# A change to a kernel

A Trainium2 kernel in raw Bass. Each change is traced through the code before it is run; then its result is given, and at the end why.

## The kernel

This version passes the check below. Parts that the changes do not touch are left out, as marked.

~~~python
from contextlib import ExitStack
import concourse.bass as bass
from concourse import mybir
ALU = mybir.AluOpType
ACT = mybir.ActivationFunctionType
AX = mybir.AxisListType
F32 = mybir.dt.float32
BF16 = mybir.dt.bfloat16
P = 128
EPS = 1e-6
MASKED = -1e30
LOWEST = -3e38
def decoder_block_kernel(
    nc, x, ctx_in, w_qkv, w_self_out, w_q, w_kv, w_cross_out, w1, b1, w2, b2,
    ln1_s, ln1_b, ln2_s, ln2_b, ln3_s, ln3_b, out,
):
    B, L, D = x.shape
    LX = ctx_in.shape[1]
    F = w1.shape[1]
    H, DK = 16, 16
    SCALE = float(DK) ** -0.5
    KC = D // P
    FC = F // P
    HF = 512
    TT = HF // P
    NV = DK + 1
    KPX = LX // 2
    NPART = 3
    Q_PARTS, K_PARTS = (0, 0, 0, 1, 1, 2), (0, 1, 2, 0, 1, 0)
    NPROD = len(Q_PARTS)
    KROWS = NPROD * DK
    SROWS = KROWS + NPART
    def dram(name, shape, dt):
        return nc.dram_tensor(name, shape, dt, kind="Internal").ap()
    q_parts = dram("q_parts", (2 * B, NPART, P, L), BF16)
    k_parts = dram("k_parts", (2 * B, NPART, P, L), BF16)
    v_aug = dram("v_aug", (B, L, H * NV), F32)
    qx_parts = dram("qx_parts", (2 * B, NPART, P, L), BF16)
    kx_parts = dram("kx_parts", (2 * B, NPART, P, LX), BF16)
    vx_aug = dram("vx_aug", (B, LX, H * NV), F32)
    self_ctx = dram("self_ctx", (2 * B, P, L), F32)
    cross_ctx = dram("cross_ctx", (2 * B, P, L), F32)
    x1_dram = dram("x1_dram", (B, L, D), F32)
    max_rows = dram("max_rows", (2, NPART, 32, P), BF16)
    def one(ap, i):
        return ap[bass.ds(i, 1)]
    def tokens(ap, b, hf):
        return one(ap, b).rearrange("b (h t p) d -> p (b h) t d", p=P, t=TT)[:, hf]
    with ExitStack() as ctx:
        def sb(name, shape, dt=F32):
            return ctx.enter_context(nc.sbuf_tensor(name, shape, dt))
        def sem(name):
            return ctx.enter_context(nc.semaphore(name))
        bank = ctx.enter_context(nc.psum_tensor("bank", [P, 8, HF], F32))
# ... lines 55 to 75 left out
        VCOLS = (L // P) * 8 * NV + 32 - NV
# ... lines 77 to 79 left out
        nx = nx_mem[:, 0:2 * TT * D].rearrange("p (h t d) -> p h t d", h=2, t=TT)
        nxT = sb("nxT", [P, 2, KC, HF])
        cT = vst_mem[:, 0:2 * KC * HF].rearrange("p (h k t) -> p h k t", h=2, k=KC)
        stats = sb("stats", [P, 2, TT, 6])
        mv = sb("mv", [P, 2, TT, 2])
        veps = sb("veps", [P, 2, TT])
        rstd = sb("rstd", [P, 2, TT])
        parts = sb("parts", [P, 4, NPART, HF], BF16)
        vst = vst_mem[:, :].rearrange("p (a t h e) -> p a t h e", a=2, t=TT, h=H)
        cx = sb("cx", [KPX, 2, D])
        cxT = sb("cxT", [P, KC, LX])
        partsx = sb("partsx", [P, KC, NPART, LX], BF16)
        restx = sb("restx", [P, KC, LX])
        vstx = sb("vstx", [KPX, 2, H, NV])
        q_st = [sb(f"q_st{w}", [SROWS, 4, L], BF16) for w in range(4)]
        k_st = [sb(f"k_st{w}", [SROWS, 4, L], BF16) for w in range(4)]
        v_cur = [nx_mem[:, VCOLS * c:VCOLS * (c + 1)] for c in range(2)]
        NPT = 16
        probs = sb("probs", [P, NPT, HF])
        mx = sb("mx", [P, 2, 2, 32])
        mxc = sb("mxc", [P, 2, 32])
        nm = sb("nm", [32, 2, NPART, P], BF16)
        nmf = sb("nmf", [32, P])
        nmr = sb("nmr", [32, P])
        o_mem = [out_mem[:, 2 * HF * i:2 * HF * i + 2 * HF] for i in range(3)]
        oT = o_mem[0].rearrange("p (h c d) -> p h c d", h=2, d=32)
        oN = o_mem[1].rearrange("p (h c d) -> p h c d", h=2, d=32)
        oC = o_mem[2].rearrange("p (h t) -> p h t", h=2)
        rest = probs[:, FC:FC + 4, :]
        hT = probs[:, 0:FC, :]
        w_in = sem("w_in")
        w_late = sem("w_late")
        consts_ok = sem("consts_ok")
        pool_const = sem("pool_const")
        ones_ok, k_ones = sem("ones_ok"), sem("k_ones")
        class Dense:
            def __init__(self, n):
                self.x_in = [sem(f"{n}_x_in{i}") for i in range(2)]
                self.o_ready = sem(f"{n}_o_ready")
                self.xn_done = sem(f"{n}_xn_done")
                self.xn_stored = [sem(f"{n}_xn_stored{i}") for i in range(2)]
                self.stat_done, self.stat_seen = sem(f"{n}_stat_done"), sem(f"{n}_stat_seen")
                self.var_ready = sem(f"{n}_var_ready")
                self.eps_done = sem(f"{n}_eps_done")
                self.rstd_ready = sem(f"{n}_rstd_ready")
                self.nx_ready = sem(f"{n}_nx_ready")
                self.tp_ready = sem(f"{n}_tp_ready")
                self.nxT_ready = sem(f"{n}_nxT_ready")
                self.p_ready = sem(f"{n}_p_ready")
                self.hi_ready = sem(f"{n}_hi_ready")
                self.rest_ready = sem(f"{n}_rest_ready")
                self.mid_done = sem(f"{n}_mid_done")
                self.parts_ready = sem(f"{n}_parts_ready")
                self.parts_stored = [sem(f"{n}_parts_stored{i}") for i in range(4)]
        A, C, E = Dense("A"), Dense("C"), Dense("E")
# ... lines 135 to 139 left out
        h_ready, h_evac = sem("h_ready"), sem("h_evac")
        xb_ready = sem("xb_ready")
        f_ready, y_done = sem("f_ready"), sem("y_done")
        y_stored = [sem(f"y_stored{i}") for i in range(2)]
        class Attention:
            def __init__(self, n, causal, kp, nkb, qp, kp_dram, v_dram, out_dram, s_banks, acc, m_banks):
                self.causal, self.kp, self.nkb, self.nk = causal, kp, nkb, kp * nkb
                self.q_dram, self.k_dram, self.v_dram, self.out_dram = qp, kp_dram, v_dram, out_dram
                self.s_banks, self.acc, self.m_banks = s_banks, acc, m_banks
                self.SB, self.MB = len(s_banks), len(m_banks)
                self.steps = []
                for hf in range(2):
                    for kb in range(4 * (hf + 1) if causal else nkb):
                        lo = max(HF * hf, P * kb) if causal else HF * hf
                        self.steps.append((hf, kb, lo, HF * (hf + 1) - lo))
                self.NS = len(self.steps)
                self.tiles = []
                if causal:
                    for qb in range(8):
                        for k0 in range(0, P * (qb + 1), HF):
                            keys = min(P * (qb + 1) - k0, HF)
                            m = min(HF // keys, 4) if keys != 384 else 1
                            self.tiles += [(range(8 * i + qb, 8 * (i + m), 8), k0, keys, k0 // HF) for i in range(0, 4, m)]
                else:
                    m = HF // self.nk
                    self.tiles += [(range(j, min(j + m, 32)), 0, self.nk, 0) for j in range(0, 32, m)]
                self.MT = len(self.tiles)
                whole, upto = sum(x[3] for x in self.steps), 0
                self.beside = []
                for x in self.steps:
                    first, upto = upto * self.MT // whole, upto + x[3]
                    self.beside.append(range(first, upto * self.MT // whole))
                self.M0 = len(self.beside[0])
                self.last = [max(s for s in range(self.NS) if self.steps[s][0] == hf) for hf in range(2)]
                self.diag = [s for s in range(self.NS) if causal and P * self.steps[s][1] >= HF * self.steps[s][0]]
                self.ND = 2 * len(self.diag)
                self.stack_in = [sem(f"{n}_stack_in{w}") for w in range(4)]
                self.v_in = [sem(f"{n}_v_in{c}") for c in range(2)]
                self.m_ready = sem(f"{n}_m_ready")
                self.m_free = sem(f"{n}_m_free")
                self.mxc_ready = sem(f"{n}_mxc_ready")
                self.nm_hi = sem(f"{n}_nm_hi")
                self.nmr_done = sem(f"{n}_nmr_done")
                self.nm_mid = sem(f"{n}_nm_mid")
                self.nm_ready = sem(f"{n}_nm_ready")
                self.rows_out = [sem(f"{n}_rows_out{i}") for i in range(2)]
                self.rows_in = [sem(f"{n}_rows_in{i}") for i in range(2)]
                self.st_ready = sem(f"{n}_st_ready")
                self.exp_done, self.exp_seen = sem(f"{n}_exp_done"), sem(f"{n}_exp_seen")
                self.mask_done = sem(f"{n}_mask_done")
                self.pv_done = sem(f"{n}_pv_done")
                self.acc_free = sem(f"{n}_acc_free")
                self.rs_done = sem(f"{n}_rs_done")
                self.oN_done = sem(f"{n}_oN_done")
                self.oC_ready = [sem(f"{n}_oC_ready{i}") for i in range(2)]
                self.oC_stored = [sem(f"{n}_oC_stored{i}") for i in range(2)]
            def tile_use(self, v, n):
                if isinstance(v, int) and v == 0:
                    return n
                return (self.MT + 1) * v + n - (n < self.M0)
            def turn_use(self, v):
                return (self.MT + 1) * (v + 1) - 1 + self.M0 * (v < 4 * B - 1)
        SA = Attention("S", True, P, L // P, q_parts, k_parts, v_aug, self_ctx, [0, 1, 2], [3, 4], [5, 6, 7])
        XA = Attention("X", False, KPX, 2, qx_parts, kx_parts, vx_aug, cross_ctx, [0, 1, 2, 3], [4, 5], [6, 7])
        LAG = 2
        TAIL = LAG + 1
        PROBS_STEPS = NPT // 4
        def sequence(eng, a, slot):
            per = 4 * a.NS
            for q in range(TAIL):
                slot(q, 0)
            with eng.Fori(0, B - 1) as b:
                for q in range(TAIL, TAIL + per):
                    slot(q, b)
            for q in range(TAIL + (B - 1) * per, B * per + TAIL):
                slot(q, 0)
        block = ctx.enter_context(nc.Block())
        @block.sync
        def _(sp):
            def load_x(ph, src, b, hf):
                sp.dma_start(xt[:, hf], tokens(src, b, hf)).then_inc(ph.x_in[hf], 16)
            def load_ctx(b):
                sp.dma_start(cx[:, :, :], one(ctx_in, b).rearrange("b (k p) d -> p (b k) d", p=KPX)).then_inc(cx_in, 16)
            for s in range(4):
                sp.sem_inc(A.parts_stored[s], 16)
# ... lines 225 to 231 left out
            def store_a(b, more):
# ... lines 233 to 236 left out
                for hf in range(2):
                    for s in range(4):
                        dst = (q_parts, k_parts)[s // 2]
                        sp.wait_ge(A.parts_ready, 10 * b + 4 * hf + s + 1)
                        sp.dma_start(one(dst, 2 * b + s % 2).rearrange("u s p t -> p (u s) t")[:, :, HF * hf:HF * hf + HF],
                                     parts[:, s]).then_inc(A.parts_stored[s], 16)
# ... lines 243 to 248 left out
                for c in range(2):
                    sp.wait_ge(A.parts_ready, 10 * b + 8 + c + 1)
                    sp.dma_start(one(kx_parts, 2 * b + c).rearrange("u s p t -> p (u s) t"),
                                 partsx[:, c]).then_inc(px_stored[c], 16)
# ... lines 253 to 257 left out
            def load_stacks(a, v0, b, sides="qk"):
                w, u = v0 % 4, v0 // 2 + 2 * b
                for s in range(NPROD):
                    for side, st, src, part, n in (("q", q_st, a.q_dram, Q_PARTS[s], L), ("k", k_st, a.k_dram, K_PARTS[s], a.nk)):
                        if side in sides:
                            sp.dma_start(st[w][DK * s:DK * s + DK, :, 0:n],
                                         one(src, u).rearrange("u s (i g d) t -> d (u s) g i t", g=2, d=DK)[:, part, w % 2]
                                         ).then_inc(a.stack_in[w], 16)
            def load_values(a, v0, b):
                c = v0 % 4 // 2
                sp.dma_start(v_cur[c][0:a.kp, 0:a.nkb * 8 * NV].rearrange("p (k e) -> p k e", k=a.nkb),
                             one(a.v_dram, v0 // 4 + b).rearrange("b (k p) (c e) -> p (b k) c e", p=a.kp, c=2)[:, :, c]
                             ).then_inc(a.v_in[c], 16)
            for s in range(4):
                sp.wait_ge(A.parts_stored[s], 16 + 16 * 2)
            for v in range(3):
                load_stacks(SA, v, 0)
            store_a(B - 1, False)
            for s in range(4):
                sp.wait_ge(A.parts_stored[s], 16 + 16 * 2 * B)
            for s in range(2):
                sp.wait_ge(v_stored[s], 16 + 16 * B)
                sp.wait_ge(px_stored[s], 16 + 16 * B)
            sp.wait_ge(vx_stored, 16 + 16 * B)
            def attention(a, then):
                def rows(v0, b):
                    v, par = v0 + 4 * b, v0 % 2
                    sp.wait_ge(a.nm_ready, v + 1)
                    sp.dma_start(max_rows[par].rearrange("s r t -> r s t"), nm[:, par]).then_inc(a.rows_out[par], 16)
                    sp.wait_ge(a.rows_out[par], 16 * (v0 // 2 + 2 * b + 1))
                    sp.dma_start(q_st[v0 % 4][KROWS:SROWS, :, :],
                                 max_rows[par].rearrange("s (i q) t -> s i (q t)", i=4)).then_inc(a.rows_in[par], 16)
                def store(v0, b, hf):
                    u = v0 // 2 + 2 * b
                    sp.wait_ge(a.oC_ready[hf], 1 + u + 1)
                    sp.dma_start(one(a.out_dram, u).rearrange("u p t -> p (u t)")[:, HF * hf:HF * hf + HF],
                                 oC[:, hf]).then_inc(a.oC_stored[hf], 16)
                def window(v0, b):
                    v = v0 + 4 * b
                    if v0 + 1 < 4 * B:
                        rows(v0 + 1, b)
                    if v0 + 3 < 4 * B:
                        sp.wait_ge(a.pv_done, PROBS_STEPS + a.NS * v)
                        load_stacks(a, v0 + 3, b)
                        if v0 % 2 == 0:
                            load_values(a, v0 + 3, b)
                    if v0 % 2:
                        store(v0, b, 0)
                        store(v0, b, 1)
                for hf in range(2):
                    sp.sem_inc(a.oC_stored[hf], 16)
                load_values(a, 1, 0)
                rows(0, 0)
                with sp.Fori(0, B - 1) as b:
                    for w in range(4):
                        window(w, b)
                for hf in range(2):
                    sp.wait_ge(a.oC_stored[hf], 16 + 16 * 2)
                then()
                for w in range(4):
                    window(4 * (B - 1) + w, 0)
                for hf in range(2):
                    sp.wait_ge(a.oC_stored[hf], 16 + 16 * 2 * B)
            def load_dense(ph, src, cdram, b, hf):
                load_x(ph, src, b, hf)
                sp.dma_start(cT[:, hf], cdram[bass.ds(2 * b, 2)].rearrange("c p t -> p c t")[:, :, HF * hf:HF * hf + HF]
                             ).then_inc(ph.x_in[hf], 16)
            def first_c():
                for hf in range(2):
                    load_dense(C, x, self_ctx, 0, hf)
# ... lines 328 to 333 left out
            def sums_c(b, hf, more):
                sp.wait_ge(C.xn_done, 2 + 2 * (2 * b + hf) + 2)
                sp.dma_start(tokens(x1_dram, b, hf), xn[:, hf]).then_inc(C.xn_stored[hf], 16)
                if more:
                    load_dense(C, x, self_ctx, b + 1, hf)
            def parts_c(b, hf):
                for c in range(2):
                    sp.wait_ge(C.parts_ready, 2 * (2 * b + hf) + c + 1)
                    sp.dma_start(one(qx_parts, 2 * b + c).rearrange("u s p t -> p (u s) t")[:, :, HF * hf:HF * hf + HF],
                                 parts[:, c]).then_inc(C.parts_stored[c], 16)
# ... lines 344 to 361 left out
            def first_e():
                for hf in range(2):
                    load_dense(E, x1_dram, cross_ctx, 0, hf)
# ... lines 365 to 367 left out
            def store_e(b, more):
                for hf in range(2):
                    n = 2 * b + hf
                    sp.wait_ge(y_done, 2 + 2 * n + 2)
                    sp.dma_start(tokens(out, b, hf), xn[:, hf]).then_inc(y_stored[hf], 16)
                    if more:
                        load_dense(E, x1_dram, cross_ctx, b + 1, hf)
# ... lines 375 to 380 left out
        def _(pe):
            def transposes(ph, n, hf, b0):
                pe.wait_ge(ph.nx_ready, n + 1)
                for k in range(KC):
                    for t in range(TT):
                        last = pe.transpose(bank[:, b0 + k, P * t:P * t + P], nx[:, hf, t, P * k:P * k + P], ident[:, :])
                    last.then_inc(ph.tp_ready, 1)
            def project(dst, w, cols, src):
                for k in range(KC):
                    last = pe.matmul(dst, w[:, k, cols], src[:, k, :], start=(k == 0), stop=(k == KC - 1))
                return last
            pe.wait_ge(w_in, 16 * 9)
            pe.wait_ge(consts_ok, 3)
            def values_a(b, hf, i):
                pe.wait_ge(v_evac, 2 + 5 * b + ((0, -1), (1, 2))[hf][i])
                for t in range(2 * i, 2 * i + 2):
                    for k in range(KC):
                        last = pe.matmul(bank[:, 6 + i, D * (t % 2):D * (t % 2) + D], nxT[:, hf, k, P * t:P * t + P],
                                         wqkv_sb[:, k, 2 * D:3 * D], start=(k == 0), stop=(k == KC - 1))
                last.then_inc(v_ready, 1)
            def dense_a(b, more):
                for hf in range(2):
                    n = 2 * b + hf
                    pe.wait_ge(A.nxT_ready, 2 * n + 2)
                    for s in range(4):
                        before = 10 * b + s if hf else 10 * b - 10 + (8 if s < 2 else 4) + s
                        pe.wait_ge(A.rest_ready, 10 + before + 1)
                        project(bank[:, 2 + s], wqkv_sb, slice(P * s, P * s + P), nxT[:, hf]).then_inc(A.p_ready, 1)
                    if hf == 0:
                        pe.wait_ge(cx_in, 16 * b + 16)
                        for k in range(KC):
                            for kb in range(2):
                                last = pe.transpose(bank[:, 0, LX * k + KPX * kb:LX * k + KPX * kb + KPX],
                                                    cx[:, kb, P * k:P * k + P], ident[0:KPX, 0:KPX])
                        last.then_inc(ctp_ready, 1)
                    values_a(b, hf, 0)
                    if hf == 0:
                        pe.wait_ge(cxT_ready, b + 1)
                    if hf == 0 or more:
                        transposes(A, n + 1, 1 - hf, 0)
                    values_a(b, hf, 1)
                for c in range(2):
                    pe.wait_ge(A.rest_ready, 10 + 10 * b + 4 + c + 1)
                    project(bank[:, 2 + c, 0:LX], wkv_sb, slice(P * c, P * c + P), cxT).then_inc(A.p_ready, 1)
                pe.wait_ge(v_evac, 2 + 5 * b + 3)
                for kb in range(2):
                    for k in range(KC):
                        last = pe.matmul(bank[0:KPX, 6, D * kb:D * kb + D], cxT[:, k, KPX * kb:KPX * kb + KPX],
                                         wkv_sb[:, k, D:2 * D], start=(k == 0), stop=(k == KC - 1))
                last.then_inc(v_ready, 1)
            transposes(A, 0, 0, 0)
            with pe.Fori(0, B - 1) as b:
                dense_a(b, True)
            dense_a(B - 1, False)
            def attention(a):
                pe.sem_inc(a.pv_done, PROBS_STEPS)
                def max_tile(v0, b, n):
                    v, w = v0 + 4 * b, v0 % 4
                    blocks, k0, keys, _ = a.tiles[n]
                    use, m = a.tile_use(v, n), a.m_banks[a.tile_use(v0, n) % a.MB]
                    if n == 0:
                        pe.wait_ge(a.stack_in[w], 16 * 2 * NPROD * (v0 // 4 + b + 1))
                    if v0 or n >= a.MB:
                        pe.wait_ge(a.m_free, use - a.MB + 1)
                    for j, (i, qb) in enumerate(divmod(x, 8) for x in blocks):
                        masked = a.causal and k0 + keys == P * (qb + 1)
                        last = pe.matmul(bank[:, m, keys * j:keys * j + keys], q_st[w][0:KROWS, i, P * qb:P * qb + P],
                                         k_st[w][0:KROWS, i, k0:k0 + keys], start=True, stop=not masked)
                        if masked:
                            last = pe.matmul(bank[:, m, keys * j + keys - P:keys * j + keys], ident_bf[:, :], causal_bf[:, :],
                                             start=False, stop=True)
                    last.then_inc(a.m_ready, 1)
                def turn(v0, b):
                    v, par = v0 + 4 * b, v0 % 2
                    use, m = a.turn_use(v0) + 4 * b * (a.MT + 1), a.m_banks[a.turn_use(v0) % a.MB]
                    if a.causal:
                        pe.wait_ge(a.mxc_ready, v + 1)
                    pe.wait_ge(a.m_free, use - (min(a.M0, a.MB - 1) if v0 < 4 * B - 1 else 0))
                    src = mxc[:, par] if a.causal else mx[:, par, 0]
                    pe.transpose(bank[0:32, m, 0:P], src, ident[:, :]).then_inc(a.m_ready, 1)
                def scores(v0, b, s, i):
                    v, w = v0 + 4 * b, v0 % 4
                    hf, kb, lo, n = a.steps[s]
                    m = a.s_banks[(4 * (a.NS * v0 + s) + i) % a.SB]
                    if s == 0 and i == 0:
                        pe.wait_ge(a.rows_in[v0 % 2], 16 * (v0 // 2 + 2 * b + 1))
                    pe.wait_ge(a.exp_done, 4 * (a.NS * v + s) + i + 1)
                    pe.matmul(bank[0:a.kp, m, 0:n], k_st[w][:, i, a.kp * kb:a.kp * kb + a.kp],
                              q_st[w][:, i, lo:lo + n], start=True, stop=True).then_inc(a.st_ready, 1)
                def weigh(v0, b, s):
                    v, w = v0 + 4 * b, v0 % 4
                    hf, kb, lo, n = a.steps[s]
                    if s == 0 and w % 2 == 0:
                        pe.wait_ge(a.v_in[w // 2], 16 * (v0 // 4 + b + 1))
                    if kb == 0:
                        pe.wait_ge(a.acc_free, 2 + 2 * v + hf - 1)
                    if s in a.diag:
                        pe.wait_ge(a.mask_done, a.ND * v + 2 * a.diag.index(s) + 2)
                    else:
                        pe.wait_ge(a.exp_done, a.SB + 4 * (a.NS * v + s) + 4)
                    for i in range(4):
                        pt = (4 * (a.NS * v0 + s) + i) % NPT
                        col = 8 * NV * kb + NV * (2 * i + w % 2)
                        last = pe.matmul(bank[32 * i:32 * i + 32, a.acc[hf], lo - HF * hf:lo - HF * hf + n],
                                         v_cur[w // 2][0:a.kp, col:col + 32],
                                         probs[0:a.kp, pt, 0:n], start=(kb == 0), stop=(s == a.last[hf]))
                    last.then_inc(a.pv_done, 1)
                def slot(q, b):
                    v0, s = q // a.NS, q % a.NS
                    some = list(a.beside[s]) if v0 + 2 < 4 * B else []
                    for i in range(4):
                        if v0 < 4 * B:
                            scores(v0, b, s, i)
                        for n in some[len(some) * i // 4:len(some) * (i + 1) // 4]:
                            max_tile(v0 + 2, b, n)
                        if i == 1 and 0 <= q - LAG < 4 * B * a.NS:
                            weigh((q - LAG) // a.NS, b, (q - LAG) % a.NS)
                    if s == 0 and v0 + 1 < 4 * B:
                        turn(v0 + 1, b)
                for v in range(2):
                    for n in range(a.MT):
                        max_tile(v, 0, n)
                        if v and n == a.M0 - 1:
                            turn(0, 0)
                sequence(pe, a, slot)
            pe.wait_ge(v_evac, 2 + 5 * B)
            pe.wait_ge(A.rest_ready, 10 + 10 * B)
            pe.wait_ge(ones_ok, 4)
            pe.wait_ge(k_ones, 1)
            attention(SA)
            def out_project(ph, w, b, hf):
                n = 2 * b + hf
                pe.wait_ge(ph.x_in[hf], 32 * b + 32)
                for i in range(2):
                    pe.wait_ge(ph.xn_done, 2 + 2 * n + i - 1)
                    for t in range(2 * i, 2 * i + 2):
                        for k in range(KC):
                            last = pe.matmul(bank[:, i, D * (t % 2):D * (t % 2) + D], cT[:, hf, k, P * t:P * t + P], w[:, k, :],
                                             start=(k == 0), stop=(k == KC - 1))
                    last.then_inc(ph.o_ready, 1)
            def dense_c(b, more):
                for hf in range(2):
                    n = 2 * b + hf
                    transposes(C, n, hf, 2)
                    if more:
                        out_project(C, wso_sb, b + 1, hf)
                    pe.wait_ge(C.nxT_ready, 2 * n + 2)
                    for c in range(2):
                        pe.wait_ge(C.rest_ready, 2 + 2 * n + c - 1)
                        project(bank[:, 4 + c], wq_sb, slice(P * c, P * c + P), nxT[:, hf]).then_inc(C.p_ready, 1)
            pe.wait_ge(SA.acc_free, 2 + 2 * 4 * B)
            pe.wait_ge(SA.exp_done, SA.SB + 4 * 4 * B * SA.NS)
            pe.wait_ge(w_late, 16 * 6)
            out_project(C, wso_sb, 0, 0)
# ... lines 535 to 540 left out
            def dense_e(b, more):
                for hf in range(2):
                    n = 2 * b + hf
                    pe.wait_ge(E.nxT_ready, 2 * n + 2)
                    for f in range(FC):
                        pe.wait_ge(h_evac, 2 + FC * n + f - 1)
                        project(bank[:, 4 + f % 2], w1_sb, slice(P * f, P * f + P), nxT[:, hf]).then_inc(h_ready, 1)
                    if hf == 0:
                        out_project(E, wco_sb, b, 1)
                    elif more:
                        out_project(E, wco_sb, b + 1, 0)
                    pe.wait_ge(h_evac, 2 + FC * n + FC)
                    for i in range(2):
                        pe.wait_ge(y_done, 2 + 2 * n + i - 1)
                        for t in range(2 * i, 2 * i + 2):
                            for f in range(FC):
                                last = pe.matmul(bank[:, 6 + i, D * (t % 2):D * (t % 2) + D], hT[:, f, P * t:P * t + P],
                                                 w2_sb[:, f, :], start=(f == 0), stop=(f == FC - 1))
                        last.then_inc(f_ready, 1)
                        if i == 0 and (hf == 0 or more):
                            transposes(E, n + 1, 1 - hf, 2)
            pe.wait_ge(XA.acc_free, 2 + 2 * 4 * B)
            pe.wait_ge(XA.exp_done, XA.SB + 4 * 4 * B * XA.NS)
            out_project(E, wco_sb, 0, 0)
            transposes(E, 0, 0, 2)
# ... lines 566 to 569 left out
        def _(act):
# ... lines 571 to 581 left out
            act.sem_inc(h_evac, 2)
            act.sem_inc(SA.exp_done, SA.SB)
            act.sem_inc(XA.exp_done, XA.SB)
            def scaled(ph, i, n, hf, b0):
                for k in range(KC):
                    act.wait_ge(ph.tp_ready, 2 * n + k + 1)
                    act.activation(nxT[:, hf, k, :], bank[:, b0 + k, :], ACT.Identity, bias=lnb_sb[:, i, k:k + 1],
                                   scale=lns_sb[:, i, k:k + 1]).then_inc(ph.nxT_ready, 1)
            act.wait_ge(w_in, 16 * 9)
            act.wait_ge(ones_ok, 4)
            def high(ph, use, dst, src):
                act.wait_ge(ph.p_ready, use + 1)
                act.copy(dst, src).then_inc(ph.hi_ready, 1)
            def middle(ph, prime, use, dst, src):
                act.wait_ge(ph.rest_ready, prime + use + 1)
                act.copy(dst, src).then_inc(ph.mid_done, 1)
            def values_a(b, hf, i):
                act.wait_ge(v_ready, 5 * b + 2 * hf + i + 1)
                for t in range(2 * i, 2 * i + 2):
                    last = act.copy(vst[:, hf, t, :, 0:DK],
                                    bank[:, 6 + i, D * (t % 2):D * (t % 2) + D].rearrange("p (h d) -> p h d", d=DK))
                last.then_inc(v_evac, 1)
            def dense_a(b, more):
                for hf in range(2):
                    n = 2 * b + hf
                    for s in range(4):
                        act.wait_ge(A.parts_stored[s], 16 * n + 16)
                        high(A, 10 * b + 4 * hf + s, parts[:, s, 0, :], bank[:, 2 + s, :])
                        if s:
                            middle(A, 10, 10 * b + 4 * hf + s - 1, parts[:, s - 1, 1, :], rest[:, s - 1])
                    if hf == 0:
                        act.wait_ge(ctp_ready, b + 1)
                        act.copy(cxT[:, :, :], bank[:, 0, 0:KC * LX].rearrange("p (k t) -> p k t", k=KC)).then_inc(cxT_ready, 1)
                    middle(A, 10, 10 * b + 4 * hf + 3, parts[:, 3, 1, :], rest[:, 3])
                    act.wait_ge(v_stored[hf], 16 * b + 16)
                    values_a(b, hf, 0)
                    if hf == 0 or more:
                        scaled(A, 0, n + 1, 1 - hf, 0)
                    values_a(b, hf, 1)
                for c in range(2):
                    act.wait_ge(px_stored[c], 16 * b + 16)
                    high(A, 10 * b + 8 + c, partsx[:, c, 0, :], bank[:, 2 + c, 0:LX])
                for c in range(2):
                    middle(A, 10, 10 * b + 8 + c, partsx[:, c, 1, :], restx[:, c])
                act.wait_ge(vx_stored, 16 * b + 16)
                act.wait_ge(v_ready, 5 * b + 5)
                for kb in range(2):
                    last = act.copy(vstx[:, kb, :, 0:DK], bank[0:KPX, 6, D * kb:D * kb + D].rearrange("p (h d) -> p h d", d=DK))
                last.then_inc(v_evac, 1)
# ... lines 631 to 634 left out
            def attention(a):
                def slot(q, b):
                    v0, s = q // a.NS, q % a.NS
                    if v0 >= 4 * B:
                        return
                    v = v0 + 4 * b
                    n = a.steps[s][3]
                    step = a.NS * v + s
                    act.wait_ge(a.pv_done, step + 1)
                    for i in range(4):
                        act.wait_ge(a.st_ready, 4 * step + i + 1)
                        use = 4 * (a.NS * v0 + s) + i
                        act.activation(probs[0:a.kp, use % NPT, 0:n], bank[0:a.kp, a.s_banks[use % a.SB], 0:n], ACT.Exp,
                                       scale=SCALE).then_inc(a.exp_done, 1)
                sequence(act, a, slot)
            attention(SA)
            with act.Fori(0, B) as b:
                for hf in range(2):
# ... lines 653 to 657 left out
                    for c in range(2):
                        middle(C, 2, 2 * n + c, parts[:, c, 1, :], rest[:, c])
            attention(XA)
            def dense_e(b, more):
                for hf in range(2):
                    n = 2 * b + hf
                    for f in range(FC):
                        act.wait_ge(h_ready, FC * n + f + 1)
                        act.activation(hT[:, f, :], bank[:, 4 + f % 2, :], ACT.Relu, bias=b1_sb[:, f:f + 1]).then_inc(h_evac, 1)
                    if hf == 0 or more:
                        scaled(E, 2, n + 1, 1 - hf, 2)
            scaled(E, 2, 0, 0, 2)
            with act.Fori(0, B - 1) as b:
                dense_e(b, True)
            dense_e(B - 1, False)
        @block.vector
        def _(dve):
            dve.memset(vst[:, :, :, :, DK:NV].rearrange("p a t h e -> p (a t h) e"), 1.0).then_inc(ones_ok, 1)
            dve.memset(vstx[:, :, :, DK:NV].rearrange("p k h e -> p (k h) e"), 1.0).then_inc(ones_ok, 1)
            dve.memset(mx[:, :, :, :].rearrange("p a b c -> p (a b c)"), LOWEST).then_inc(ones_ok, 1)
            dve.memset(nx_mem[:, 2 * VCOLS - 32 + NV:2 * VCOLS], 0.0).then_inc(ones_ok, 1)
            for ph, k in ((A, 10), (C, 2)):
                dve.sem_inc(ph.rest_ready, k)
            for ph in (C, E):
                dve.sem_inc(ph.xn_done, 2)
            dve.sem_inc(y_done, 2)
            for a in (SA, XA):
                dve.sem_inc(a.acc_free, 2)
                for hf in range(2):
                    dve.sem_inc(a.oC_ready[hf], 1)
# ... lines 688 to 696 left out
            def normalize(ph, src, n, hf):
                dve.wait_ge(ph.rstd_ready, n + 1)
                for t in range(TT):
                    last = dve.tensor_scalar(nx[:, hf, t, :], src[:, hf, t, :], mv[:, hf, t, 0:1], rstd[:, hf, t:t + 1],
                                             ALU.subtract, ALU.mult)
                last.then_inc(ph.nx_ready, 1)
            def split(ph, use, dst, src, hi):
                dve.wait_ge(ph.hi_ready, use + 1)
                dve.tensor_tensor(dst, src, hi, ALU.subtract).then_inc(ph.rest_ready, 1)
            def norm_a(b, hf):
                dve.wait_ge(A.x_in[hf], 16 * b + 16)
                moments(A, xt, 2 * b + hf, hf)
                normalize(A, xt, 2 * b + hf, hf)
            def dense_a(b, more):
                for hf in range(2):
                    for s in range(4):
                        split(A, 10 * b + 4 * hf + s, rest[:, s], bank[:, 2 + s, :], parts[:, s, 0, :])
                    if more:
                        norm_a(b + 1, hf)
                for c in range(2):
                    split(A, 10 * b + 8 + c, restx[:, c], bank[:, 2 + c, 0:LX], partsx[:, c, 0, :])
# ... lines 718 to 722 left out
            def attention(a):
                def max_tile(v0, b, n):
                    v, par = v0 + 4 * b, v0 % 2
                    blocks, _, keys, part = a.tiles[n]
                    use, m = a.tile_use(v, n), a.m_banks[a.tile_use(v0, n) % a.MB]
                    dve.wait_ge(a.m_ready, use + 1)
                    dve.tensor_reduce(mx[:, par, part, blocks.start:blocks[-1] + 1:blocks.step],
                                      bank[:, m, 0:len(blocks) * keys].rearrange("p (q k) -> p q k", k=keys), AX.X, ALU.max
                                      ).then_inc(a.m_free, 1)
                    if a.causal and n == a.MT - 1:
                        dve.wait_ge(a.m_free, use + 1)
                        dve.tensor_tensor(mxc[:, par], mx[:, par, 0], mx[:, par, 1], ALU.max).then_inc(a.mxc_ready, 1)
                def negate(v0, b):
                    v = v0 + 4 * b
                    use, m = a.turn_use(v0) + 4 * b * (a.MT + 1), a.m_banks[a.turn_use(v0) % a.MB]
                    if v0:
                        dve.wait_ge(a.nm_ready, v)
                    dve.wait_ge(a.m_ready, use + 1)
                    dve.tensor_scalar(nmf[:, :], bank[0:32, m, 0:P], -1.0, None, ALU.mult).then_inc(a.m_free, 1)
                def turn_sums(v0, b, hf):
                    v = v0 + 4 * b
                    dve.wait_ge(a.oN_done, 2 + 2 * v + hf - 1)
                    dve.wait_ge(a.pv_done, PROBS_STEPS + a.NS * v + a.last[hf] + 1)
                    dve.transpose(oT[:, hf].rearrange("p c d -> p (c d)"), bank[:, a.acc[hf], :]).then_inc(a.acc_free, 1)
                def turn_back(v0, b, hf):
                    v, u = v0 + 4 * b, v0 // 2 + 2 * b
                    dve.wait_ge(a.oN_done, 2 + 2 * v + hf + 1)
                    dve.wait_ge(a.oC_stored[hf], 16 * u + 16)
                    dve.transpose(oC[:, hf, :], oN[:, hf].rearrange("p c d -> p (c d)")).then_inc(a.oC_ready[hf], 1)
                def slot(q, b):
                    v0, s = q // a.NS, q % a.NS
                    some = a.beside[s] if v0 + 2 < 4 * B else []
                    cut = len(some) - len(some) // 2
                    for n in some[:cut]:
                        max_tile(v0 + 2, b, n)
                    for hf in range(2):
                        v1, s1 = divmod(q - LAG, a.NS)
                        if 0 <= v1 < 4 * B and s1 == a.last[hf]:
                            turn_sums(v1, b, hf)
                        v1, s1 = divmod(q - TAIL, a.NS)
                        if v1 >= 0 and v1 % 2 and s1 == a.last[hf]:
                            turn_back(v1, b, hf)
                    for n in some[cut:]:
                        max_tile(v0 + 2, b, n)
                    if s == 0 and v0 + 1 < 4 * B:
                        negate(v0 + 1, b)
                for v in range(2):
                    for n in range(a.MT):
                        max_tile(v, 0, n)
                        if v and n == a.M0 - 1:
                            negate(0, 0)
                sequence(dve, a, slot)
# ... lines 775 to 784 left out
            def ahead_c(b, hf):
                dve.wait_ge(C.xn_stored[hf], 16 * b + 16)
                residual(C, b, hf)
# ... lines 788 to 796 left out
            for hf in range(2):
                dve.wait_ge(SA.oC_stored[hf], 16 + 16 * 2 * B)
            for hf in range(2):
                ahead_c(0, hf)
# ... lines 801 to 807 left out
            def ahead_e(b, hf):
                dve.wait_ge(y_stored[hf], 16 * b + 16)
                residual(E, b, hf)
            def dense_e(b, more):
                for hf in range(2):
                    n = 2 * b + hf
                    if hf == 0:
                        ahead_e(b, 1)
                        normalize(E, xn, n + 1, 1)
                    elif more:
                        ahead_e(b + 1, 0)
                        normalize(E, xn, n + 1, 0)
                    dve.wait_ge(xb_ready, n + 1)
                    for i in range(2):
                        dve.wait_ge(f_ready, 2 * n + i + 1)
                        dve.tensor_tensor(xn[:, hf, 2 * i:2 * i + 2, :], xt[:, hf, 2 * i:2 * i + 2, :],
                                          bank[:, 6 + i, :].rearrange("p (t d) -> p t d", t=2), ALU.add).then_inc(y_done, 1)
            for hf in range(2):
                dve.wait_ge(XA.oC_stored[hf], 16 + 16 * 2 * B)
            ahead_e(0, 0)
            normalize(E, xn, 0, 0)
            with dve.Fori(0, B - 1) as b:
                dense_e(b, True)
            dense_e(B - 1, False)
        @block.gpsimd
        def _(pool):
            pool.memset(ident[:, :], 0.0).then_inc(pool_const, 1)
            pool.memset(ident_bf[:, :], 0.0).then_inc(pool_const, 1)
            pool.memset(causal_bf[:, :], 0.0).then_inc(pool_const, 1)
            pool.memset(minus_half[:, :], -0.5).then_inc(pool_const, 1)
            pool.memset(eps_sb[:, :], EPS).then_inc(pool_const, 1)
            pool.memset(minus_one[:, :], -1.0).then_inc(pool_const, 1)
            pool.memset(zeros[:, :], 0.0).then_inc(pool_const, 1)
            pool.wait_ge(pool_const, 7)
            for t in (ident, ident_bf):
                pool.affine_select(out=t[:, :], in_=t[:, :], compare_op=ALU.not_equal, fill=1.0, base=0,
# ... lines 844 to 846 left out
            def deviation(ph, n, hf):
                pool.wait_ge(ph.var_ready, n + 1)
                pool.tensor_tensor(veps[:, hf, :], mv[:, hf, :, 1], eps_sb[:, :], ALU.add).then_inc(ph.eps_done, 1)
                pool.wait_ge(ph.eps_done, n + 1)
                pool.tensor_tensor(rstd[:, hf, :], veps[:, hf, :], minus_half[:, :], ALU.pow).then_inc(ph.rstd_ready, 1)
            def lowest(ph, use, src, mid, low):
                pool.wait_ge(ph.mid_done, use + 1)
                pool.tensor_tensor(low, src, mid, ALU.subtract).then_inc(ph.parts_ready, 1)
            def dense_a(b, more):
                for hf in range(2):
                    for s in range(4):
                        lowest(A, 10 * b + 4 * hf + s, rest[:, s], parts[:, s, 1, :], parts[:, s, 2, :])
                        if s == 1 and more:
                            deviation(A, 2 * (b + 1) + hf, hf)
                for c in range(2):
                    lowest(A, 10 * b + 8 + c, restx[:, c], partsx[:, c, 1, :], partsx[:, c, 2, :])
            for hf in range(2):
                deviation(A, hf, hf)
            with pool.Fori(0, B - 1) as b:
                dense_a(b, True)
            dense_a(B - 1, False)
            pool.wait_ge(A.parts_ready, 10 * B)
            for w in range(4):
                last = pool.memset(k_st[w][KROWS:SROWS, :, :], 1.0)
            last.then_inc(k_ones, 1)
            for a in (SA, XA):
                pool.sem_inc(a.oN_done, 2)
            def attention(a):
                def mask(v0, b, s):
                    for p in range(2):
                        use = 4 * (a.NS * v0 + s) + 2 * p
                        pool.wait_ge(a.exp_done, a.SB + use + 2 + 4 * b * 4 * a.NS)
                        pool.sem_inc(a.exp_seen, 1)
                        tri = probs[:, use % NPT:use % NPT + 2, 0:P]
                        pool.affine_select(out=tri, in_=tri, compare_op=ALU.is_ge, fill=0.0, base=0,
                                           pattern=[[0, 2], [1, P]], channel_multiplier=-1).then_inc(a.mask_done, 1)
                def negated_parts(v0, b):
                    v, par = v0 + 4 * b, v0 % 2
                    if v0 >= 2:
                        pool.wait_ge(a.rows_in[par], 16 * (v0 // 2 + 2 * b))
                    pool.wait_ge(a.m_free, a.turn_use(v0) + 4 * b * (a.MT + 1) + 1)
                    pool.tensor_tensor(nm[:, par, 0, :], nmf[:, :], zeros[:, :], ALU.add).then_inc(a.nm_hi, 1)
                    pool.wait_ge(a.nm_hi, v + 1)
                    pool.tensor_tensor(nmr[:, :], nmf[:, :], nm[:, par, 0, :], ALU.subtract).then_inc(a.nmr_done, 1)
                    pool.wait_ge(a.nmr_done, v + 1)
                    pool.tensor_tensor(nm[:, par, 1, :], nmr[:, :], zeros[:, :], ALU.add).then_inc(a.nm_mid, 1)
                    pool.wait_ge(a.nm_mid, v + 1)
                    pool.tensor_tensor(nm[:, par, 2, :], nmr[:, :], nm[:, par, 1, :], ALU.subtract).then_inc(a.nm_ready, 1)
                def divide(v0, b, hf):
                    v, g, u = v0 + 4 * b, v0 % 2, v0 // 2 + 2 * b
                    if not g:
                        pool.wait_ge(a.oC_ready[hf], 1 + u)
                    pool.wait_ge(a.acc_free, 2 + 2 * v + hf + 1)
                    pool.tensor_tensor(rs[:, hf, :], oT[:, hf, :, DK], minus_one[:, :], ALU.pow).then_inc(a.rs_done, 1)
                    pool.wait_ge(a.rs_done, 2 * v + hf + 1)
                    pool.tensor_tensor(oN[:, hf, :, DK * g:DK * g + DK], oT[:, hf, :, 0:DK],
                                       rs[:, hf, :].unsqueeze(2).to_broadcast([P, 16, DK]), ALU.mult).then_inc(a.oN_done, 1)
                def slot(q, b):
                    v0, s = q // a.NS, q % a.NS
                    for hf in range(2):
                        v1, s1 = divmod(q - LAG, a.NS)
                        if 0 <= v1 < 4 * B and s1 == a.last[hf]:
                            divide(v1, b, hf)
                    if v0 < 4 * B and s in a.diag:
                        mask(v0, b, s)
                    if s == 0 and v0 + 1 < 4 * B:
                        negated_parts(v0 + 1, b)
                negated_parts(0, 0)
                sequence(pool, a, slot)
            attention(SA)
            def dense_c(b, more):
                for hf in range(2):
                    n = 2 * b + hf
                    if more:
                        deviation(C, n + 2, hf)
                    for c in range(2):
                        lowest(C, 2 * n + c, rest[:, c], parts[:, c, 1, :], parts[:, c, 2, :])
# ... lines 924 to 937 left out
_PRE = "L0_xattn_"
_INS = ["x", "ctx_1024"] + [_PRE + n for n in (
    "W_qkv", "W_self_out", "W_q", "W_kv", "W_cross_out", "W1", "b1", "W2", "b2",
    "ln1_scale", "ln1_bias", "ln2_scale", "ln2_bias", "ln3_scale", "ln3_bias")]
def kernel(**inputs):
# ... lines 943 to 948 left out
    for name in _INS:
        a = _np.ascontiguousarray(inputs[name])
        arrays[f"in_{name}_dram"] = a
        args.append(nc.dram_tensor(f"in_{name}_dram", a.shape, _mybir.dt.from_np(a.dtype), kind="ExternalInput").ap())
    shape = arrays["in_x_dram"].shape
    args.append(nc.dram_tensor("out_0_dram", shape, _mybir.dt.float32, kind="ExternalOutput").ap())
# ... lines 955 to 958 left out
~~~

## The check

Each version is built for the chip and then run in the instruction-level simulator with its race detector on. The run must end, and the outputs must be finite and agree with the reference within bounds. A version can fail by a data race, a semaphore race, a deadlock, NaN or inf, wrong values, a read of memory that it has not written, or a refusal by the build. The simulator fills memory that was never written with NaN and refuses most reads of bytes that still belong to an earlier tile. The race detector takes semaphore waits and drains, with what follows from them, as order. Queue order serves between TensorE's matmuls and transposes, except in the row-tile case below; on another engine it does not order a compute instruction's write after an earlier compute instruction's read, whatever the distance. It also counts as data races, when nothing orders them, two engines on one PSUM bank and 32-partition quadrant, reads included; two matmuls from different row tiles of one tiling mode into one bank and quadrant; and two Pool instructions in which different Q7 cores both read or both write the same 16 partitions, the cores being counted from each operand's start partition. A wait on an engine's compute instruction covers its earlier compute instructions. Most reads of SBUF or PSUM bytes last written under another tensor's name are refused, padding included.

## Change 1, to the kernel above

~~~diff
--- before.py
+++ after.py
@@ -29,7 +29,8 @@
     Q_PARTS, K_PARTS = (0, 0, 0, 1, 1, 2), (0, 1, 2, 0, 1, 0)
     NPROD = len(Q_PARTS)
     KROWS = NPROD * DK
-    SROWS = KROWS + NPART
+    MROWS = P - NPART
+    ONES_BF2 = 1.0019378662109375
     def dram(name, shape, dt):
         return nc.dram_tensor(name, shape, dt, kind="Internal").ap()
     q_parts = dram("q_parts", (2 * B, NPART, P, L), BF16)
@@ -91,8 +92,8 @@
         partsx = sb("partsx", [P, KC, NPART, LX], BF16)
         restx = sb("restx", [P, KC, LX])
         vstx = sb("vstx", [KPX, 2, H, NV])
-        q_st = [sb(f"q_st{w}", [SROWS, 4, L], BF16) for w in range(4)]
-        k_st = [sb(f"k_st{w}", [SROWS, 4, L], BF16) for w in range(4)]
+        q_st = [sb(f"q_st{w}", [P, 4, L], BF16) for w in range(4)]
+        k_st = [sb(f"k_st{w}", [P, 4, L], BF16) for w in range(4)]
         v_cur = [nx_mem[:, VCOLS * c:VCOLS * (c + 1)] for c in range(2)]
         NPT = 16
         probs = sb("probs", [P, NPT, HF])
@@ -111,7 +112,7 @@
         w_late = sem("w_late")
         consts_ok = sem("consts_ok")
         pool_const = sem("pool_const")
-        ones_ok, k_ones = sem("ones_ok"), sem("k_ones")
+        ones_ok, st_filled = sem("ones_ok"), sem("st_filled")
         class Dense:
             def __init__(self, n):
                 self.x_in = [sem(f"{n}_x_in{i}") for i in range(2)]
@@ -146,7 +147,7 @@
                 self.causal, self.kp, self.nkb, self.nk = causal, kp, nkb, kp * nkb
                 self.q_dram, self.k_dram, self.v_dram, self.out_dram = qp, kp_dram, v_dram, out_dram
                 self.s_banks, self.acc, self.m_banks = s_banks, acc, m_banks
-                self.SB, self.MB = len(s_banks), len(m_banks)
+                self.SB, self.AB, self.MB = len(s_banks), len(acc), len(m_banks)
                 self.steps = []
                 for hf in range(2):
                     for kb in range(4 * (hf + 1) if causal else nkb):
@@ -199,11 +200,14 @@
                 return (self.MT + 1) * v + n - (n < self.M0)
             def turn_use(self, v):
                 return (self.MT + 1) * (v + 1) - 1 + self.M0 * (v < 4 * B - 1)
-        SA = Attention("S", True, P, L // P, q_parts, k_parts, v_aug, self_ctx, [0, 1, 2], [3, 4], [5, 6, 7])
-        XA = Attention("X", False, KPX, 2, qx_parts, kx_parts, vx_aug, cross_ctx, [0, 1, 2, 3], [4, 5], [6, 7])
+        SA = Attention("S", True, P, L // P, q_parts, k_parts, v_aug, self_ctx, [0, 1, 2], [3], [4, 5, 6, 7])
+        XA = Attention("X", False, KPX, 2, qx_parts, kx_parts, vx_aug, cross_ctx, [0, 1, 2, 3], [4], [5, 6, 7])
         LAG = 2
         TAIL = LAG + 1
         PROBS_STEPS = NPT // 4
+        def fill_stacks(eng, w):
+            for st, value in ((q_st[w], 0.0), (k_st[w], ONES_BF2)):
+                eng.memset(st[KROWS:P, :, :].rearrange("p i t -> p (i t)").bitcast(F32), value).then_inc(st_filled, 1)
         def sequence(eng, a, slot):
             per = 4 * a.NS
             for q in range(TAIL):
@@ -285,7 +289,7 @@
                     sp.wait_ge(a.nm_ready, v + 1)
                     sp.dma_start(max_rows[par].rearrange("s r t -> r s t"), nm[:, par]).then_inc(a.rows_out[par], 16)
                     sp.wait_ge(a.rows_out[par], 16 * (v0 // 2 + 2 * b + 1))
-                    sp.dma_start(q_st[v0 % 4][KROWS:SROWS, :, :],
+                    sp.dma_start(q_st[v0 % 4][MROWS:P, :, :],
                                  max_rows[par].rearrange("s (i q) t -> s i (q t)", i=4)).then_inc(a.rows_in[par], 16)
                 def store(v0, b, hf):
                     u = v0 // 2 + 2 * b
@@ -444,8 +448,8 @@
                         pe.wait_ge(a.m_free, use - a.MB + 1)
                     for j, (i, qb) in enumerate(divmod(x, 8) for x in blocks):
                         masked = a.causal and k0 + keys == P * (qb + 1)
-                        last = pe.matmul(bank[:, m, keys * j:keys * j + keys], q_st[w][0:KROWS, i, P * qb:P * qb + P],
-                                         k_st[w][0:KROWS, i, k0:k0 + keys], start=True, stop=not masked)
+                        last = pe.matmul(bank[:, m, keys * j:keys * j + keys], q_st[w][0:MROWS, i, P * qb:P * qb + P],
+                                         k_st[w][0:MROWS, i, k0:k0 + keys], start=True, stop=not masked)
                         if masked:
                             last = pe.matmul(bank[:, m, keys * j + keys - P:keys * j + keys], ident_bf[:, :], causal_bf[:, :],
                                              start=False, stop=True)
@@ -473,7 +477,7 @@
                     if s == 0 and w % 2 == 0:
                         pe.wait_ge(a.v_in[w // 2], 16 * (v0 // 4 + b + 1))
                     if kb == 0:
-                        pe.wait_ge(a.acc_free, 2 + 2 * v + hf - 1)
+                        pe.wait_ge(a.acc_free, 2 + 2 * v + hf - a.AB + 1)
                     if s in a.diag:
                         pe.wait_ge(a.mask_done, a.ND * v + 2 * a.diag.index(s) + 2)
                     else:
@@ -481,7 +485,7 @@
                     for i in range(4):
                         pt = (4 * (a.NS * v0 + s) + i) % NPT
                         col = 8 * NV * kb + NV * (2 * i + w % 2)
-                        last = pe.matmul(bank[32 * i:32 * i + 32, a.acc[hf], lo - HF * hf:lo - HF * hf + n],
+                        last = pe.matmul(bank[32 * i:32 * i + 32, a.acc[hf % a.AB], lo - HF * hf:lo - HF * hf + n],
                                          v_cur[w // 2][0:a.kp, col:col + 32],
                                          probs[0:a.kp, pt, 0:n], start=(kb == 0), stop=(s == a.last[hf]))
                     last.then_inc(a.pv_done, 1)
@@ -506,7 +510,7 @@
             pe.wait_ge(v_evac, 2 + 5 * B)
             pe.wait_ge(A.rest_ready, 10 + 10 * B)
             pe.wait_ge(ones_ok, 4)
-            pe.wait_ge(k_ones, 1)
+            pe.wait_ge(st_filled, 8)
             attention(SA)
             def out_project(ph, w, b, hf):
                 n = 2 * b + hf
@@ -672,6 +676,7 @@
             dense_e(B - 1, False)
         @block.vector
         def _(dve):
+            fill_stacks(dve, 0)
             dve.memset(vst[:, :, :, :, DK:NV].rearrange("p a t h e -> p (a t h) e"), 1.0).then_inc(ones_ok, 1)
             dve.memset(vstx[:, :, :, DK:NV].rearrange("p k h e -> p (k h) e"), 1.0).then_inc(ones_ok, 1)
             dve.memset(mx[:, :, :, :].rearrange("p a b c -> p (a b c)"), LOWEST).then_inc(ones_ok, 1)
@@ -743,7 +748,7 @@
                     v = v0 + 4 * b
                     dve.wait_ge(a.oN_done, 2 + 2 * v + hf - 1)
                     dve.wait_ge(a.pv_done, PROBS_STEPS + a.NS * v + a.last[hf] + 1)
-                    dve.transpose(oT[:, hf].rearrange("p c d -> p (c d)"), bank[:, a.acc[hf], :]).then_inc(a.acc_free, 1)
+                    dve.transpose(oT[:, hf].rearrange("p c d -> p (c d)"), bank[:, a.acc[hf % a.AB], :]).then_inc(a.acc_free, 1)
                 def turn_back(v0, b, hf):
                     v, u = v0 + 4 * b, v0 // 2 + 2 * b
                     dve.wait_ge(a.oN_done, 2 + 2 * v + hf + 1)
@@ -831,6 +836,8 @@
             dense_e(B - 1, False)
         @block.gpsimd
         def _(pool):
+            fill_stacks(pool, 1)
+            pool.wait_ge(st_filled, 2)
             pool.memset(ident[:, :], 0.0).then_inc(pool_const, 1)
             pool.memset(ident_bf[:, :], 0.0).then_inc(pool_const, 1)
             pool.memset(causal_bf[:, :], 0.0).then_inc(pool_const, 1)
@@ -862,13 +869,13 @@
                     lowest(A, 10 * b + 8 + c, restx[:, c], partsx[:, c, 1, :], partsx[:, c, 2, :])
             for hf in range(2):
                 deviation(A, hf, hf)
+            pool.wait_ge(A.rstd_ready, 2)
+            for w in (2, 3):
+                fill_stacks(pool, w)
+            pool.wait_ge(st_filled, 8)
             with pool.Fori(0, B - 1) as b:
                 dense_a(b, True)
             dense_a(B - 1, False)
-            pool.wait_ge(A.parts_ready, 10 * B)
-            for w in range(4):
-                last = pool.memset(k_st[w][KROWS:SROWS, :, :], 1.0)
-            last.then_inc(k_ones, 1)
             for a in (SA, XA):
                 pool.sem_inc(a.oN_done, 2)
             def attention(a):
~~~

### Trace

1. Hunks in order.
- Constants: `SROWS` goes; `MROWS = P - NPART` = 125 and `ONES_BF2` arrive.
- `q_st`, `k_st` grow from 99 to 128 partitions; bytes per partition are unchanged.
- Semaphore `k_ones` becomes `st_filled`.
- `self.AB = len(acc)`. SA: acc [3], max banks [4..7]. XA: acc [4], max banks [5,6,7].
- `fill_stacks` memsets rows 96:128 as F32, with one increment of `st_filled` per memset.
- The max-row DMA targets rows 125:128.
- `max_tile` contracts over 0:125.
- `weigh` and `turn_sums` index `acc[hf % a.AB]`; the `acc_free` wait changes.
- PE waits `st_filled` 8.
- DVE begins with `fill_stacks(dve, 0)`.
- Pool begins with `fill_stacks(pool, 1)` and `wait_ge(st_filled, 2)`.
- Pool later waits `rstd_ready` 2, fills w = 2, 3 and waits 8. The `parts_ready` wait and the old memset are gone.

2. Fill value. The bf16 pair 1.0, 1.0 is 0x3F803F80. As fp32 it is 1 + 0x3F80/2^23 = 1 + 16256/8388608 = 1.0019378662109375, which equals `ONES_BF2`. Two zeros are 0.0. Rows of 4*L bf16 hold a whole number of 4-byte words. The value is right.

3. Does the wider contraction change the numbers? In `max_tile`, rows 96..124 are q = 0 times k = 1, so they add zero. In `scores`, rows 96..124 add zero and rows 125..127 carry the three negated max parts times 1. The max-row DMA writes 125:128 while `max_tile` reads 0:125, which are disjoint. `load_stacks` writes 0:96, apart from the fills. The sums are the same as before.

4. Who writes rows 96:128 before the first read? PE waits `st_filled` 8, the total of 4 stacks times 2 memsets, so that wait needs every increment. The max-row DMA follows `nm_ready`, which Pool raises after its own wait for 8, so the DMA follows the fills too. Both are covered.

5. The removed pair `wait_ge(A.parts_ready, 10 * B)` and `k_ones`: did it order Pool's reads of `rest` before ACT's Exp writes into the aliased `probs`? The first Exp waits `st_ready`. Its `scores` waits `rows_in`, whose DMA follows `nm_ready`. Pool's `negated_parts` stands after all of `dense_a`, and a wait on an engine's compute instruction covers its earlier compute instructions. The chain survives the removal.

6. One accumulator bank. `weigh` at kb == 0 now waits 2 + 2v + hf - 1 + 1 = 2 + 2v + hf. With 2 primed, v=0 hf=0 needs none. v=0 hf=1 needs 3, the first `turn_sums`. v=1 hf=0 needs 4, both. Each is exactly the preceding drain of the bank. Deadlock? In SA, last = [3, 11]. DVE drains step 3 in slot 5, after PE's `weigh` of step 3 at i == 1 of slot 5. PE's `weigh` of step 4 comes in slot 6. DVE needs at most the tiles PE issues within slot 5 first. In XA, last = [1, 3]: drains in slots 3 and 5, next weighs in slots 4 and 6. No cycle appears.

7. Bank rotation of SA's max tiles. Tiles per qb are 1, 2, 4, 4, 5, 6, 8, 8, so MT = 38 and one batch uses 4 * 39 = 156 turns. 156 % 4 = 0, so the static bank index agrees across `Fori` trips. The `turn` wait of use - min(4, 3) = use - 3 frees the occupant four uses back. Bank 4, newly a max bank, was last read by `split`; PE waits `rest_ready` 10 + 10*B, and `split` itself follows ACT's `high` through `hi_ready`. This is sound.

8. The same for XA, now MB = 3. MT depends on LX, whose value is not printed. KC*LX must fit 512 columns, so LX is at most 256. With LX = 256, m = 2, MT = 16 and a batch uses 4 * 17 = 68; 68 % 3 = 2, while the former 68 % 2 was 0. The index `a.tile_use(v0, n) % a.MB` ignores b. At the start of a later trip the true use U therefore gets bank (U - 68) % 3 = (U - 2) % 3, the bank of use U - 2. The wait gives only `m_free` >= U - 2, which covers uses 0 to U - 3. DVE may still be reading the bank of use U - 2. That would be a PSUM data race in cross attention, given B > 1 and this LX. With LX = 128, MT = 8 and 36 % 3 = 0, and it would not occur.

9. The fill at the head of the Pool queue:
`fill_stacks(pool, 1)`
`pool.wait_ge(st_filled, 2)`
`pool.memset(ident[:, :], 0.0)`
The fill operands start at partition 96, so counted from there cores 0 and 1 write partitions 96..127. The `ident` memset starts at 0, so cores 6 and 7 write those same partitions. The Trainium skill (GPSIMD Engine Reference) states that consecutive Pool instructions are not a barrier between the Q7 cores, and the check counts two such writes as a data race when nothing orders them. The wait for 2 must therefore mean that both Pool fills are finished.

10. Does it mean that? Vector opens with `fill_stacks(dve, 0)`, whose two memsets also carry `.then_inc(st_filled, 1)`. No wait precedes either engine's fills. Up to this point four increments exist: two from Vector, two from Pool. The value 2 is reachable as DVE+DVE, DVE+Pool or Pool+Pool.

11. Timing, for the likely meeting. Each memset covers 4*L bf16 = 2L words per partition; with L = 1024 (eight query blocks of 128) that is 2048 elements. At one element per cycle Vector takes about 2.1 us each and Pool about 1.7 us each. After about 2.2 us one increment from each engine may be in, and the wait passes with Pool's second memset unfinished. Nothing orders Vector's increments against this wait, so which increments meet it is undetermined whatever the durations.

12. Do other waits have the same form? The wait for 8 on Pool and on PE takes the full total, so it is unambiguous. `ones_ok` gets four printed increments, all from Vector, and `pool_const` seven, all from Pool. `wait_ge(A.rstd_ready, 2)` counts Pool's own two deviations. Only the wait for 2 is a partial count over two unordered producers.

13. Legality of the new operands. The memsets start at partition 96 and span 32, in SBUF, at a 4-byte dtype. SBUF per partition does not grow. No printed line gives the build a ground to refuse.

14. Weighing. The earliest fault is `pool.wait_ge(st_filled, 2)`, present on every schedule and met in the preamble. Unordered increments from Vector and Pool can both meet it, which is a semaphore race. Its consequence, overlapping writes by different Q7 cores in the fill and `ident` memsets, would be a data race and is the nearest rival. The XA bank rotation comes much later and depends on LX. The forecast is a semaphore race.

Verdict before the run: it fails with a semaphore race (chance of passing: 5 in 100).

### Result

The version failed with a semaphore race.

~~~text
SemaphoreRace: Pool (I-10949) waits for semaphore $105 st_filled >= 2, which can be met by Pool (I-10946) (incremented it to 1), Pool (I-10947) (incremented it to 2) and also by DVE (I-8862) (incremented it to 3), DVE (I-8863) (incremented it to 4): on hardware the wait may pass after either.
~~~

## Trying a fix

Steps 9 to 11 found it: in the message, `st_filled >= 2` is met by I-10946 and I-10947, the fills of `fill_stacks(pool, 1)`, or by I-8862 and I-8863 of `fill_stacks(dve, 0)`. The wait must count all four early increments.

~~~diff
--- before.py
+++ after.py
@@ -838,5 +838,5 @@
         def _(pool):
             fill_stacks(pool, 1)
-            pool.wait_ge(st_filled, 2)
+            pool.wait_ge(st_filled, 4)
             pool.memset(ident[:, :], 0.0).then_inc(pool_const, 1)
             pool.memset(ident_bf[:, :], 0.0).then_inc(pool_const, 1)
~~~

Exactly four increments precede this wait, and Vector's two stand behind no wait, so 4 means all landed and cannot deadlock. Pool's fills of stacks 2 and 3 come later in its own order; both waits for 8 still take the total. The main risk is the XA rotation of step 8: with LX = 256 and B of at least 3, its three max banks do not divide 68 uses and a hidden data race would show. Chance of passing: 77 in 100.

The patched version passed the check.

The run confirms that `pool.wait_ge(st_filled, 4)` closes the race; it was not run on a chip. The patch cures the fault, since the wait now implies both Pool fills. It gives up one overlap: Pool also waits for Vector's two fills. "The wait must count all four" is too strong: a separate semaphore for Vector's fills, with the totals adjusted, would also do. The pass leaves step 8's drift at other shapes untested.

## Why change 1 failed

The deciding rule comes from the check's semaphore race: among equal increments, as here, one that a wait does not count is safe only when ordered after the wait or after the increments that it counted. Vector's pair was ordered after neither. At 4 nothing early is left uncounted, and Pool's later fills follow the wait in its own order.

Before the change, the `ident` memset had no fill in front of it. The ones memsets came after `pool.wait_ge(A.parts_ready, 10 * B)`, and `k_ones` had one increment, from Pool alone.

A chip can be harmed: an early pass lets different Q7 cores write partitions 96 to 127 at once. Whether the timing strikes was not run.

The trace in hindsight. Steps 9 and 10 decided it: the wait for 2 guards Pool's own fills, yet Vector's two increments can meet it.

Step 8 is false in "given B > 1 and this LX". `Fori(0, B - 1)` followed by `dense_a(B - 1, ...)` shows an exclusive end, so B = 2 gives only b = 0, and the tail slots use static indices. At LX = 256 the bank drift needs B of at least 3. The patched version keeps these bank lists and indices, and its run reported no such race at the checked shapes; B and LX are not printed, and other shapes were not run.

The pass also closes, for the checker, the single accumulator bank of step 6 and the removed waits of step 5. Step 11's durations are estimates.

To carry over. When a helper with a built-in increment is called from two engines, check every wait below the semaphore's full total: if it is meant to cover one engine's increments, the other engine must not be able to supply them.
